# A change to a kernel

A Trainium2 kernel in Tile. Each change is traced through the code before it is run; then its result is given, and at the end why.

## The inputs

The reference program's inputs, by name, type and shape:

~~~text
r_batch_user: int32 [16384, 69]
r_batch_label: int32 [16384, 1]
L0_rec_emb: float32 [100001, 96]
L0_rec_W1: float32 [384, 64]
L0_rec_b1: float32 [64]
L0_rec_a1: float32 [64]
L0_rec_W2: float32 [64, 16]
L0_rec_b2: float32 [16]
L0_rec_W3: float32 [16, 1]
L0_rec_b3: float32 [1]
L0_rec_Wf1: float32 [1056, 200]
L0_rec_bf1: float32 [200]
L0_rec_af1: float32 [200]
L0_rec_Wf2: float32 [200, 80]
L0_rec_bf2: float32 [80]
L0_rec_af2: float32 [80]
L0_rec_Wf3: float32 [80, 1]
L0_rec_bf3: float32 [1]
L0_rec_window: float32 [10, 69]
~~~

## The kernel

This version passes the check below.

~~~python
from contextlib import ExitStack
import numpy as np
import concourse.bass as bass
import concourse.tile as tile
from concourse import mybir
from concourse._compat import with_exitstack
from concourse.masks import make_identity
F32 = mybir.dt.float32
I32 = mybir.dt.int32
U8 = mybir.dt.uint8
AF = mybir.ActivationFunctionType
ALU = mybir.AluOpType
PSUM = bass.MemoryType.PSUM
P = 128
B, F, E, G = 16384, 69, 96, 10
ITEM_NUM = 100000
H1, H2 = 64, 16
D1, D2 = 200, 80
DH = D1 // 2
BLK = 512
NBLK = B // BLK
FM = 64
NTAIL = F - FM
NS = BLK // FM
NMAIN = BLK // NS
NCH = NMAIN + NTAIL
NQ = BLK // P
NT = NCH * 4
NCOL = NT + NQ
NPAIR = NBLK * NCH // 2
S_DICE = float(1.0 / np.sqrt(1.0 + 1e-9))
S_BN = float(1.0 / np.sqrt(1.0 + 1e-5))
POOL_LAG = 9
NIDS = 4
EARLY = 20
CLOSE = 8
ROW_BYTES = 4 * E
SLOT = 3
SP_CHUNKS = [2 * (10 * s + 8) + 1 for s in range(109)]
SP_RING = 4
ACT_CHUNKS = [2 * (8 * s + 11) for s in range(136)]
ACT_RING = 3
ACT_ROWS = 16
ACT_STEPS = -(-P // ACT_ROWS)
SINGLES = SP_CHUNKS + ACT_CHUNKS
NSB = (len(SINGLES) + P - 1) // P
NSEM = 8
RING_BYTES = 4096
def chunk_of(c):
    n, k = divmod(c, NCH)
    if n == NBLK - 1 and k >= EARLY:
        k = NMAIN + k - EARLY if k < EARLY + NTAIL else k - NTAIL
    return n, k
class Pack:
    def __init__(self, **shapes):
        self.places, self.width = {}, 0
        for name, (row, n, m) in shapes.items():
            self.places[name] = slice(row, row + n), slice(self.width, self.width + m)
            self.width += m
    def of(self, tile, name):
        p, c = self.places[name]
        return tile[p, c]
    def fill(self, **values):
        t = np.zeros((P, self.width), np.float32)
        for name, v in values.items():
            p, c = self.places[name]
            t[p, c] = v
        return t
NEAR = Pack(
    W1=(0, E, 4 * H1),
    b1=(E, 1, H1),
    a1=(0, P, 1),
    W2T=(0, H2, 2 * H1),
    W3=(0, H2, 1),
    b2=(0, H2, 1),
    b3=(0, P, 1),
    wtile=(0, P, 2 * G),
)
FAR = Pack(
    wrow=(0, E, NTAIL * G),
    Wf1=(0, E, (G + 1) * D1),
    Wf2=(0, DH, 2 * D2),
    Wf3=(0, D2, 1),
    bf1=(0, DH, 2),
    af1=(0, DH, 2),
    bf2=(0, D2, 1),
    af2=(0, D2, 1),
    bf3=(0, P, 1),
)
@with_exitstack
def rec_kernel(
    ctx: ExitStack,
    tc: tile.TileContext,
    idx0: bass.AP,
    idx: bass.AP,
    emb: bass.AP,
    rows: bass.AP,
    single_rows: bass.AP,
    near: bass.AP,
    far: bass.AP,
    out: bass.AP,
    ring: bass.AP,
):
    nc = tc.nc
    row_bytes = rows.bitcast(U8).rearrange("(o n) k -> o (n k)", o=1)
    const = ctx.enter_context(tc.tile_pool(name="const", bufs=1))
    ipool = ctx.enter_context(tc.tile_pool(name="ipool", bufs=2))
    upool = ctx.enter_context(tc.tile_pool(name="upool", bufs=17))
    tpool = ctx.enter_context(tc.tile_pool(name="tpool", bufs=4))
    ypool = ctx.enter_context(tc.tile_pool(name="ypool", bufs=7))
    rpool = ctx.enter_context(tc.tile_pool(name="rpool", bufs=2))
    bpool = ctx.enter_context(tc.tile_pool(name="bpool", bufs=2))
    xpool = ctx.enter_context(tc.tile_pool(name="xpool", bufs=1))
    def by_field(ap):
        return ap.rearrange("e (s o) -> e s o", o=1).to_broadcast([ap.shape[0], NS, FM])
    ids = {0: const.tile([P, NCOL], I32, name="ids0")}
    nc.sync.dma_start(out=ids[0], in_=idx0)
    def load_ids(n):
        t = ipool.tile([P, NIDS, NCOL], I32, tag="ids", name=f"ids{n}")
        nc.sync.dma_start(out=t.rearrange("p b n -> p (b n)"), in_=idx[(n - 1) // NIDS])
        for k in range(NIDS):
            ids[n + k] = t[:, k, :]
    offsets = const.tile([P, NSB, P], I32, name="offsets")
    nc.sync.dma_start(out=offsets.rearrange("p b r -> p (b r)"), in_=single_rows)
    nc.vector.tensor_scalar(offsets, offsets, 3, None, ALU.mult)
    nc.vector.tensor_scalar(offsets, offsets, 7, None, ALU.logical_shift_left)
    wn = const.tile([P, NEAR.width], F32, name="wn")
    nc.sync.dma_start(out=wn, in_=near)
    wf = const.tile([P, FAR.width], F32, name="wf")
    nc.sync.dma_start(out=wf, in_=far)
    ident = const.tile([P, P], F32, name="ident")
    make_identity(nc, ident)
    w1 = NEAR.of(wn, "W1").rearrange("e (k h) -> e k h", h=H1)
    Cq = const.tile([E + 1, H1], F32, name="Cq")
    nc.vector.tensor_add(Cq[0:E, :], w1[:, 0, :], w1[:, 2, :])
    nc.vector.tensor_copy(Cq[E : E + 1], NEAR.of(wn, "b1"))
    Wp = w1[:, 3, :]
    As = [const.tile([P, NMAIN // 4, H1], F32, name=f"A{i}") for i in range(2)]
    nc.vector.tensor_sub(As[0][0:E, 0, :], w1[:, 1, :], w1[:, 2, :])
    nc.vector.tensor_copy(As[0][0:E, 1:, :], As[0][0:E, 0:1, :].to_broadcast([E, NMAIN // 4 - 1, H1]))
    nc.vector.tensor_copy(As[1][0:E], As[0][0:E])
    A = As[0][0:E, 0, :]
    uTs = [[const.tile([P, 512], F32, name=f"uT{v}_{i}") for i in range(3)] for v in range(4)]
    def ones():
        for i in range(3):
            for v in range(4):
                nc.vector.tensor_copy(
                    uTs[v][i][E:P, :].rearrange("e (s f) -> e s f", f=FM),
                    by_field(ident[E:P, E + v * NS : E + (v + 1) * NS]),
                )
    qTs = []
    for i in range(2):
        t = const.tile([E + 1, BLK], F32, name=f"qT{i}")
        nc.vector.memset(t[E : E + 1, :], 1.0)
        qTs.append(t)
    a1c = NEAR.of(wn, "a1")
    na1c = const.tile([P, 1], F32, name="na1c")
    nc.vector.tensor_scalar(na1c, a1c, -1.0, 1.0, ALU.mult, ALU.add)
    w3 = NEAR.of(wn, "W3")
    w3b = const.tile([H2, E], F32, name="w3b")
    nc.vector.tensor_copy(w3b, w3.to_broadcast([H2, E]))
    b2m = const.tile([H2, P], F32, name="b2m")
    nc.vector.tensor_copy(b2m, NEAR.of(wn, "b2").to_broadcast([H2, P]))
    v2 = const.tile([P, 32], F32, name="v2")
    nc.vector.memset(v2, 0.0)
    vrep = const.tile([P, E], F32, name="vrep")
    bb = const.tile([P, 1], F32, name="bb")
    R = NEAR.of(wn, "wtile")
    wr = FAR.of(wf, "wrow").rearrange("e (f g) -> e f g", g=G)
    wf1 = FAR.of(wf, "Wf1").rearrange("e (k n) -> e k n", n=D1)
    wf2 = FAR.of(wf, "Wf2").rearrange("e (k n) -> e k n", n=D2)
    wf3 = FAR.of(wf, "Wf3")
    bf1c = [FAR.of(wf, "bf1")[:, i : i + 1] for i in range(2)]
    af1c = [FAR.of(wf, "af1")[:, i : i + 1] for i in range(2)]
    bf2c = FAR.of(wf, "bf2")
    af2c = FAR.of(wf, "af2")
    bf3c = FAR.of(wf, "bf3")
    res = const.tile([P, NBLK * NQ], F32, name="res")
    def dice_weights(b, a, name):
        sb, sa, sna = (const.tile(list(b.shape), F32, name=f"{name}_{k}") for k in range(3))
        nc.vector.tensor_scalar_mul(sb, b, S_BN * S_DICE)
        nc.vector.tensor_scalar_mul(sa, a, S_BN)
        nc.vector.tensor_scalar(sna, a, -S_BN, S_BN, ALU.mult, ALU.add)
        return sb, sa, sna
    dice1 = [dice_weights(b, a, f"dice1_{i}") for i, (b, a) in enumerate(zip(bf1c, af1c))]
    dice2 = dice_weights(bf2c, af2c, "dice2")
    with tc.tile_pool(name="prep_ps", bufs=1, space=PSUM) as pps:
        pv = pps.tile([P, E], F32, name="pv")
        nc.tensor.matmul(pv, NEAR.of(wn, "W2T"), w3b, start=True, stop=True)
        nc.vector.tensor_copy(vrep, pv)
        for i in range(2):
            nc.vector.tensor_copy(v2[i * H1 : (i + 1) * H1, i : i + 1], pv[i * H1 : (i + 1) * H1, 0:1])
        pb = pps.tile([P, 1], F32, name="pb")
        nc.tensor.matmul(pb, b2m, w3, start=True, stop=True)
        nc.vector.tensor_add(bb, pb, NEAR.of(wn, "b3"))
    ps_tr = ctx.enter_context(tc.tile_pool(name="ps_tr", bufs=2, space=PSUM))
    ps_h = ctx.enter_context(tc.tile_pool(name="ps_h", bufs=2, space=PSUM))
    ps_x = ctx.enter_context(tc.tile_pool(name="ps_x", bufs=2, space=PSUM))
    ps_acc = ctx.enter_context(tc.tile_pool(name="ps_acc", bufs=1, space=PSUM))
    acc = ps_acc.tile([E, 3, 2, NS, G], F32, tag="acc", name="acc")
    ps_m = ctx.enter_context(tc.tile_pool(name="ps_m", bufs=1, space=PSUM))
    V = const.tile([E, NTAIL, D1], F32, name="V")
    def tail_weights(f):
        nc.vector.tensor_scalar_mul(V[:, f, :], wf1[:, 0, :], wr[:, f, 0:1])
        for g in range(1, G):
            nc.vector.scalar_tensor_tensor(
                V[:, f, :], wf1[:, g, :], wr[:, f, g : g + 1], V[:, f, :], ALU.mult, ALU.add
            )
    def gather(table, dst, index):
        nc.gpsimd.indirect_dma_start(
            out=dst,
            out_offset=None,
            in_=table,
            in_offset=bass.IndirectOffsetOnAxis(ap=index, axis=0),
        )
    places = {}
    class Singles:
        def __init__(self, name, engine, kind, chunks, first, buffers, group):
            self.name, self.engine, self.kind, self.group = name, engine, kind, group
            self.chunks, self.first, self.buffers = chunks, first, buffers
            self.sems = [tc.alloc_semaphore(f"{name}{k}") for k in range(NSEM)]
            self.given = [0] * NSEM
        def load(self, s, start):
            i, stop = self.first + s, min(P, start + self.group)
            _, values = nc.values_load_multi_w_load_instructions(
                offsets[i % P : i % P + 1, i // P, start:stop],
                engines=[self.kind],
                min_val=0,
                max_val=ITEM_NUM * ROW_BYTES,
                skip_runtime_bounds_check_because="offsets of rows of the table",
            )
            self.values = dict(enumerate(values, start))
        def fetch(self, s, start, stop):
            b, k = self.buffers[s % len(self.buffers)], s % NSEM
            for r in range(start, stop):
                if r % self.group == 0:
                    self.load(s, r)
                d = self.engine.dma_start(
                    out=ring[r : r + 1, b], in_=row_bytes[:, bass.ds(self.values[r], ROW_BYTES)]
                ).then_inc(self.sems[k], 16)
                tc.no_tile_sem_insts.add(d.ins.name)
                tc.declare_no_dep(d.ins, group=f"ring{b}", reason="a buffer's readers have waited for its rows")
                fresh.setdefault(b, []).append(d.ins)
            if stop == P:
                for ins in fresh.pop(b):
                    tc.add_to_no_dep_group(f"ring{b}", ins)
                self.given[k] += 16 * P
                places[self.chunks[s]] = b, self.sems[k], self.given[k]
    fresh = {}
    def single(c, t):
        return places.get(c) if t == SLOT else None
    def wait_for_single(c, t):
        if single(c, t):
            nc.tensor.wait_ge(*single(c, t)[1:])
    def read_rows(op, out, u, c, t, other, **how):
        at = single(c, t)
        ins = op(out, ring[:, at[0]].bitcast(F32) if at else u[:, 4 * (c % 2) + t, :], other, **how)
        if at:
            tc.declare_no_dep(ins.ins, group=f"ring{at[0]}", reason="waited for by semaphore")
    def head_gather(n):
        q = bpool.tile([P, NQ, E], F32, tag="q", name=f"q{n}")
        for k in range(NQ):
            gather(emb, q[:, k, :], ids[n][:, NT + k : NT + k + 1])
        return q
    def head_turn(n, q):
        pq = ps_x.tile([E, BLK], F32, tag="x", name=f"pq{n}")
        for k in range(NQ):
            nc.tensor.transpose(pq[:, k * P : (k + 1) * P], q[:, k, :], ident)
        nc.vector.tensor_copy(qTs[n % 2][0:E, 0:BLK], pq)
    def head_rows(n):
        for h in range(2):
            pc = ps_x.tile([P, NMAIN // 8, H1], F32, tag="x", name=f"pc{n}_{h}")
            for k in range(NMAIN // 8):
                x = (h * NMAIN // 8 + k) * 4 * NS
                nc.tensor.matmul(pc[E:P, k, :], qTs[n % 2][:, x : x + 4 * NS], Cq, start=True, stop=True)
            nc.scalar.copy(As[n % 2][E:P, h * NMAIN // 8 : (h + 1) * NMAIN // 8, :], pc[E:P])
    turns = [0] * 4
    def room(k):
        v = k % 4 if k < NMAIN else turns.index(min(turns))
        turns[v] += 1
        return uTs[v][turns[v] % len(uTs[v])]
    def fetch(i, between=None):
        u = upool.tile([P, 8, E], F32, tag="u", name=f"u{i}")
        uT = []
        quT = tpool.tile([E, 2, 512], F32, tag="quT", name=f"quT{i}")
        for j in range(2):
            if j == 1 and between:
                between()
            n, k = chunk_of(2 * i + j)
            ptr = ps_tr.tile([E, 512], F32, tag="tr", name=f"ptr{i}_{j}")
            for t in range(4):
                if single(2 * i + j, t):
                    wait_for_single(2 * i + j, t)
                else:
                    gather(rows, u[:, 4 * j + t, :], ids[n][:, 4 * k + t : 4 * k + t + 1])
                read_rows(nc.tensor.transpose, ptr[:, t * P : (t + 1) * P], u, 2 * i + j, t, ident)
            uT.append(room(k))
            nc.vector.tensor_copy(uT[j][0:E], ptr)
            q = qTs[n % 2][0:E]
            if k < NMAIN:
                nc.vector.tensor_tensor(
                    quT[:, j, :].rearrange("e (s f) -> e s f", f=FM),
                    ptr.rearrange("e (s f) -> e s f", f=FM),
                    by_field(q[:, k * NS : (k + 1) * NS]),
                    ALU.mult,
                )
            else:
                nc.vector.tensor_tensor(quT[:, j, :], ptr, q[:, 0:BLK], ALU.mult)
        return u, uT, quT
    def hidden(i, uT, quT):
        ph = ps_h.tile([P, 512], F32, tag="h", name=f"ph{i}")
        places = [chunk_of(2 * i + j) for j in range(2)]
        sums = [ph[j * H1 : (j + 1) * H1, :] for j in range(2)]
        for (n, k), p in zip(places, sums):
            if k >= NMAIN:
                nc.tensor.matmul(p, Cq, qTs[n % 2], start=True, stop=False)
        for j, ((n, k), p) in enumerate(zip(places, sums)):
            if k < NMAIN:
                nc.tensor.matmul(p, As[n % 2][:, k // 4, :], uT[j], start=True, stop=False)
            else:
                nc.tensor.matmul(p, A, uT[j][0:E], start=False, stop=False)
        for j, p in enumerate(sums):
            nc.tensor.matmul(p, Wp, quT[:, j, :], start=False, stop=True)
        y = ypool.tile([P, 512], F32, tag="y", name=f"y{i}")
        nc.scalar.activation(y, ph, AF.Sigmoid, scale=S_DICE)
        gates[i] = ph
        ys[i] = y
    def product(i):
        ph, y = gates.pop(i), ys[i]
        nc.vector.scalar_tensor_tensor(y, y, na1c, ph, ALU.mult, ALU.mult)
        nc.vector.scalar_tensor_tensor(y, ph, a1c, y, ALU.mult, ALU.add)
    def attend_rows(b, n):
        pr = ps_x.tile([P, 512], F32, tag="x", name=f"prow{b}")[0 : 32 * n]
        for k in range(n):
            nc.tensor.matmul(pr[32 * k : 32 * (k + 1), :], v2, ys[b + k], start=True, stop=True)
        row = rpool.tile([P, 512], F32, tag="row", name=f"row{b}")[0 : 32 * n]
        nc.scalar.copy(row, pr)
        bands[b] = row
    def attend_tail(i, j, y, uT):
        n, k = chunk_of(2 * i + j)
        pa = ps_x.tile([E, 512], F32, tag="x", name=f"pa{i}_{j}")
        nc.tensor.matmul(pa, vrep[j * H1 : (j + 1) * H1, :], y[j * H1 : (j + 1) * H1, :], start=True, stop=True)
        nc.vector.scalar_tensor_tensor(pres[n][:, k - NMAIN, :], pa, bb[0:E], uT[j][0:E], ALU.add, ALU.mult)
    def turn_band(b, n):
        row = bands.pop(b)
        pt = ps_x.tile([P, 4, n, 32], F32, tag="x", name=f"patt{b}")
        for t in range(4):
            nc.tensor.transpose(
                pt[:, t].rearrange("p k j -> p (k j)"), row[:, t * P : (t + 1) * P], ident[0 : 32 * n, 0 : 32 * n]
            )
        turned[b] = pt
    def weigh(b, n):
        pt = turned.pop(b)
        rw = rpool.tile([P, 16, 2, 2 * G], F32, tag="rw", name=f"rw{b}")[:, 0 : 4 * n]
        for j in range(2):
            nc.vector.scalar_tensor_tensor(
                rw[:, :, j, :],
                pt.rearrange("p t k j -> p (t k) j")[:, :, j : j + 1].to_broadcast([P, 4 * n, 2 * G]),
                bb,
                R.rearrange("p (o g) -> p o g", o=1).to_broadcast([P, 4 * n, 2 * G]),
                ALU.add,
                ALU.mult,
            )
        for k in range(n):
            rws[b + k] = rw[:, k::n]
            ys.pop(b + k)
    def pool_sums(i):
        u, rw = us.pop(i), rws.pop(i)
        todo = [(j, *chunk_of(2 * i + j)) for j in range(2)]
        todo = [(j, n, k) for j, n, k in todo if k < NMAIN]
        if not todo:
            return
        pa = acc[:, i % 3]
        for j, n, k in todo:
            for t in range(4):
                read_rows(
                    nc.tensor.matmul,
                    pa[:, j, 2 * t : 2 * t + 2, :].rearrange("e n g -> e (n g)"),
                    u,
                    2 * i + j,
                    t,
                    rw[:, t, j, :],
                    start=True,
                    stop=True,
                )
        accs[i] = pa, todo
    def pool_copy(i):
        if i not in accs:
            return
        pa, todo = accs.pop(i)
        if len(todo) == 2:
            _, n, k = todo[0]
            nc.vector.tensor_copy(
                pooled[n][:, :, k * NS : (k + 2) * NS].rearrange("e g s -> e s g"),
                pa.rearrange("e j s g -> e (j s) g"),
            )
        else:
            j, n, k = todo[0]
            nc.vector.tensor_copy(
                pooled[n][:, :, k * NS : (k + 1) * NS].rearrange("e g s -> e s g"), pa[:, j]
            )
    def dice(x, g, p, b, weights):
        sb, sa, sna = weights
        nc.scalar.activation(g, p, AF.Sigmoid, bias=sb, scale=S_BN * S_DICE)
        nc.scalar.activation(g, g, AF.Identity, bias=sa, scale=sna)
        nc.vector.scalar_tensor_tensor(x, p, b, g, ALU.add, ALU.mult)
    KTOP = G + 1 + NTAIL
    def top1(n, cols, h, part, p1):
        if part == 0:
            banks, tag = (ps_h, "h") if n == NBLK - 1 and cols.start >= BLK // 2 and h == 1 else (ps_m, "m")
            p1 = banks.tile([DH, BLK], F32, tag=tag, name=f"p1_{n}_{h}_{cols.start}")[:, cols]
        for k in range(part * KTOP // 4, (part + 1) * KTOP // 4):
            if k < NTAIL:
                w, x = V[:, k], pres[n][:, k, cols]
            elif k == NTAIL:
                w, x = wf1[:, G], qTs[n % 2][0:E, cols]
            else:
                w, x = wf1[:, k - NTAIL - 1], pooled[n][:, k - NTAIL - 1, cols]
            nc.tensor.matmul(p1, w[:, h * DH : (h + 1) * DH], x, start=(k == 0), stop=(k == KTOP - 1))
        if part < 3:
            return p1
        g1 = xpool.tile([DH, BLK], F32, tag="g1", name=f"g1_{n}_{h}_{cols.start}")[:, cols]
        dice(x1s[n][:, h, cols], g1, p1, bf1c[h], dice1[h])
    def top2(n, cols):
        x2 = xpool.tile([D2, BLK], F32, tag="x2", name=f"x2_{n}_{cols.start}")[:, cols]
        g2 = xpool.tile([DH, BLK], F32, tag="g1", name=f"g2_{n}_{cols.start}")[0:D2, cols]
        p2 = ps_m.tile([D2, BLK], F32, tag="m", name=f"p2_{n}_{cols.start}")[:, cols]
        for i in range(2):
            nc.tensor.matmul(p2, wf2[:, i, :], x1s[n][:, i, cols], start=(i == 0), stop=(i == 1))
        dice(x2, g2, p2, bf2c, dice2)
        return x2
    def top3(n, cols, x2):
        k0, k1 = cols.start // P, cols.stop // P
        p3 = ps_m.tile([P, k1 - k0], F32, tag="m", name=f"p3_{n}_{cols.start}")
        for k in range(k1 - k0):
            nc.tensor.matmul(p3[:, k : k + 1], x2[:, k * P : (k + 1) * P], wf3, start=True, stop=True)
        nc.vector.tensor_scalar(res[:, n * NQ + k0 : n * NQ + k1], p3, bf3c, None, ALU.add)
    def store(n):
        p4 = ps_x.tile([n, P], F32, tag="x", name="p4")
        nc.tensor.transpose(p4, res[:, 0:n], ident)
        r = ypool.tile([P, 512], F32, tag="y", name="r")[0:n, 0:P]
        nc.vector.tensor_copy(r, p4)
        nc.sync.dma_start(out=out[0 : n * P].rearrange("(m p) o -> m (p o)", p=P), in_=r)
    def top3_last(x2):
        p3 = ps_m.tile([1, P], F32, tag="m", name="p3_last")
        nc.tensor.matmul(p3, wf3, x2, start=True, stop=True)
        r = ypool.tile([P, 512], F32, tag="y", name="r1")[0:1, 0:P]
        nc.vector.tensor_scalar(r, p3, bf3c[0:1], None, ALU.add)
        nc.sync.dma_start(out=out[B - P :].rearrange("p o -> o p"), in_=r)
    pooled, pres, x1s, x2s, qs, us, hs, ys, bands, rws, p1s, gates, turned, accs = ({} for _ in range(14))
    def top_steps(n, cols):
        def half(h, part):
            if n not in x1s:
                x1s[n] = xpool.tile([DH, 2, BLK], F32, tag="x1", name=f"x1_{n}")
            p1s[n] = top1(n, cols, h, part, p1s.get(n))
        steps = [lambda h=h, part=part: half(h, part) for h in range(2) for part in range(4)]
        steps.append(lambda: x2s.__setitem__(n, top2(n, cols)))
        if n * BLK + cols.stop < B:
            steps.append(lambda: top3(n, cols, x2s.pop(n)))
        else:
            steps.append(lambda: top3_last(x2s.pop(n)))
        return steps
    def rows_of(b, n):
        return lambda: attend_rows(b, n)
    def spread_of(b, n):
        def work():
            turn_band(b, n)
            weigh(b, n)
        return work
    def pool_of(k):
        def work():
            pool_sums(k)
            pool_copy(k)
        return work
    def hidden_of(k):
        def work():
            hidden(k, *hs[k])
            product(k)
        return work
    def sums_of(k):
        return lambda: hidden(k, *hs[k])
    def product_of(k):
        return lambda: product(k)
    def tails_of(k):
        def work():
            uT = hs.pop(k)[0]
            for j in range(2):
                if chunk_of(2 * k + j)[1] >= NMAIN:
                    attend_tail(k, j, ys[k], uT)
        return work
    def fetch_of(k, between=()):
        def work():
            for j in range(2):
                n = chunk_of(2 * k + j)[0]
                if n not in pooled:
                    pooled[n] = bpool.tile([E, G, BLK], F32, tag="pooled", name=f"pooled{n}")
                    pres[n] = xpool.tile([E, NTAIL, BLK], F32, tag="pre", name=f"pre{n}")
            u, uT, quT = fetch(k, lambda: [w() for w in between])
            us[k], hs[k] = u, (uT, quT)
        return work
    plan = {}
    def at(step, *work):
        plan.setdefault(step, []).extend(work)
    by_sync = Singles("sp", nc.sync, mybir.EngineType.SP, SP_CHUNKS, 0, range(SP_RING), 32)
    for s, m in enumerate(SP_CHUNKS):
        at(max(0, m // 2 - 6), lambda s=s: by_sync.fetch(s, 0, P))
    by_scalar = Singles(
        "act",
        nc.scalar,
        mybir.EngineType.Activation,
        ACT_CHUNKS,
        len(SP_CHUNKS),
        range(SP_RING, SP_RING + ACT_RING),
        2 * ACT_ROWS,
    )
    turn = {}
    for s, m in enumerate(ACT_CHUNKS):
        for k in range(ACT_STEPS):
            turn.setdefault(m // 2 - 2 - ACT_STEPS + k, []).append((s, k * ACT_ROWS, min(P, (k + 1) * ACT_ROWS)))
    def scalar_rows(i):
        for s, start, stop in turn.get(i, []):
            by_scalar.fetch(s, start, stop)
    c = NPAIR - CLOSE
    e = c - CLOSE
    for i in range(e):
        if i >= 7 and i % 4 == 3 and i < e - 1:
            at(i, rows_of(i - 7, 4))
        if i >= 4:
            at(i, tails_of(i - 4))
        if i >= 8 and i % 4 == 0:
            at(i, lambda b=i - 8: turn_band(b, 4))
        if i >= 2:
            at(i, sums_of(i - 2))
        at(i, lambda i=i: scalar_rows(i))
        pools = [] if i < POOL_LAG else [i - POOL_LAG]
        if i == e - 2:
            pools.append(i - POOL_LAG + 1)
        elif i == e - 1:
            pools = [i - POOL_LAG + 1]
        at(i, *[lambda k=k: pool_sums(k) for k in pools])
        if i >= 3:
            at(i, product_of(i - 3))
        at(i, *[lambda k=k: pool_copy(k) for k in ([] if i <= POOL_LAG else [i - POOL_LAG - 1, i - POOL_LAG][: 1 + (i == e - 1)])])
        if i == e - 2:
            at(i, rows_of(c - 16, 4))
        elif i == e - 1:
            at(i, lambda: turn_band(c - 16, 4))
        at(i, fetch_of(i))
        if i >= 8 and i % 4 == 0:
            at(i, lambda b=i - 8: weigh(b, 4))
        elif i == e - 1:
            at(i, lambda: weigh(c - 16, 4))
    at(e, product_of(e - 3), lambda: pool_copy(e - POOL_LAG), tails_of(e - 4))
    for i in range(e, c):
        if (i - 3) % 4 == 3:
            at(i, rows_of(i - 6, 4))
        at(i, tails_of(i - 3))
        if (i - 4) % 4 == 3:
            at(i, spread_of(i - 7, 4))
        at(i, hidden_of(i - 2), lambda i=i: scalar_rows(i))
        for k in {0: (-16, -15), 1: (-14,), 2: (-13,), 3: (-12, -11), 4: (-10, -9), 7: (-8, -7)}.get(i - e, ()):
            at(i, pool_of(c + k))
        at(i, fetch_of(i))
    at(c, pool_of(c - 6), pool_of(c - 5), tails_of(c - 3), hidden_of(c - 2), fetch_of(c))
    at(c + 1, tails_of(c - 2), hidden_of(c - 1), fetch_of(c + 1))
    at(c + 2, rows_of(c - 4, 4), tails_of(c - 1), hidden_of(c), spread_of(c - 4, 4), pool_of(c - 4), fetch_of(c + 2))
    at(c + 3, pool_of(c - 3), pool_of(c - 2), hidden_of(c + 1), fetch_of(c + 3, [hidden_of(c + 2)]))
    at(c + 4, pool_of(c - 1), fetch_of(c + 4, [hidden_of(c + 3)]))
    at(c + 5, rows_of(c, 4), spread_of(c, 4), pool_of(c), fetch_of(c + 5, [hidden_of(c + 4)]))
    at(c + 6, pool_of(c + 1), pool_of(c + 2), fetch_of(c + 6, [hidden_of(c + 5)]))
    at(c + 7, pool_of(c + 3), rows_of(c + 4, 2), fetch_of(c + 7, [spread_of(c + 4, 2), hidden_of(c + 6)]))
    for n in range(NBLK):
        first, end = n * NCH // 2, ((n + 1) * NCH - 1) // 2
        if n > 0:
            if n % NIDS == 1:
                at(max(0, first - 50), lambda n=n: load_ids(n))
            at(first - 14, lambda n=n: qs.__setitem__(n, head_gather(n)))
            at(first - 11, lambda n=n: head_turn(n, qs.pop(n)))
            at(first - 9, lambda n=n: head_rows(n))
        if n < NBLK - 2:
            for s, work in enumerate(top_steps(n, slice(0, BLK))):
                at(end + POOL_LAG + 4 + s, work)
        elif n == NBLK - 2:
            for s, work in enumerate(top_steps(n, slice(0, BLK))):
                at(end + POOL_LAG + 1 + s // 2, work)
    for f in range(NTAIL):
        at(2 + 2 * f, lambda f=f: tail_weights(f))
    quarter = [top_steps(NBLK - 1, slice(r * P, (r + 1) * P)) for r in range(NQ)]
    for s, step in enumerate([1, 1, 1, 2, 2, 2, 2, 3, 3, 3]):
        at(c - 8 + step, quarter[0][s])
    for s, step in enumerate([5, 5, 5, 5, 6, 6, 6, 6, 7, 9]):
        at(c - 8 + step, quarter[1][s])
    d = NPAIR
    at(d, pool_of(c + 4), hidden_of(c + 7), pool_of(c + 5), *quarter[2][0:4], rows_of(c + 6, 2), quarter[2][4])
    at(d, spread_of(c + 6, 2), *quarter[2][5:8], pool_of(c + 6), quarter[2][8], pool_of(c + 7))
    at(d, quarter[2][9], quarter[3][0], lambda: store(B // P - 1), *quarter[3][1:])
    with tc.manual_schedule():
        qs[0] = head_gather(0)
        head_turn(0, qs.pop(0))
        head_rows(0)
        ones()
        for i in range(NPAIR + 1):
            for work in plan.pop(i, []):
                work()
    assert not plan
def kernel(**inputs):
    import concourse.bacc as bacc
    from concourse.bass_utils import run_bass_kernel_spmd
    x = {k.removeprefix("L0_rec_").removeprefix("r_"): np.asarray(v) for k, v in inputs.items()}
    user = x["batch_user"].reshape(NBLK, BLK, F)
    main = user[:, :, :FM].reshape(NBLK, NMAIN * 4, P).transpose(0, 2, 1)
    tail = user[:, :, FM:].reshape(NBLK, NQ, P, NTAIL).transpose(0, 2, 3, 1).reshape(NBLK, P, NTAIL * NQ)
    labels = x["batch_label"].reshape(NBLK, NQ, P).transpose(0, 2, 1)
    window = x["window"]
    wtile = np.zeros((2, FM, 2, G), np.float32)
    for n in range(2):
        wtile[n, :, n, :] = window[:, :FM].T
    ids = np.concatenate([main, tail, labels], axis=2)
    groups = np.concatenate([ids[1:], ids[:1]], axis=0).reshape(-1, NIDS, P, NCOL)
    def side_by_side(a, n):
        return a.reshape(n, -1, a.shape[1]).transpose(1, 0, 2).reshape(-1, n * a.shape[1])
    singles = np.zeros((P, NSB, P), np.int32)
    for s, m in enumerate(SINGLES):
        n, k = chunk_of(m)
        singles[s % P, s // P] = ids[n][:, 4 * k + SLOT]
    arrays = {
        "idx0": ids[0],
        "idx": groups.transpose(0, 2, 1, 3).reshape(-1, P, NIDS * NCOL),
        "emb": x["emb"],
        "rows": np.concatenate([x["emb"][:ITEM_NUM], np.zeros((1, E), np.float32)], axis=0),
        "single_rows": singles.reshape(P, -1),
        "near": NEAR.fill(
            W1=side_by_side(x["W1"], 4),
            b1=x["b1"],
            a1=np.tile(x["a1"], 2)[:, None],
            W2T=np.tile(x["W2"].T, 2),
            W3=x["W3"],
            b2=x["b2"][:, None],
            b3=x["b3"],
            wtile=wtile.reshape(P, 2 * G),
        ),
        "far": FAR.fill(
            wrow=window[:, FM:].T.reshape(-1),
            Wf1=side_by_side(x["Wf1"], G + 1),
            Wf2=side_by_side(x["Wf2"], 2),
            Wf3=x["Wf3"],
            bf1=x["bf1"].reshape(2, DH).T,
            af1=x["af1"].reshape(2, DH).T,
            bf2=x["bf2"][:, None],
            af2=x["af2"][:, None],
            bf3=x["bf3"],
        ),
    }
    arrays = {f"in_{k}": np.ascontiguousarray(v) for k, v in arrays.items()}
    nc = bacc.Bacc("TRN2", target_bir_lowering=False, num_devices=1, dynamic_dma_scratch_size=RING_BYTES)
    args = [
        nc.dram_tensor(k, v.shape, mybir.dt.from_np(v.dtype), kind="ExternalInput").ap() for k, v in arrays.items()
    ]
    out = nc.dram_tensor("out_0", (B, 1), F32, kind="ExternalOutput").ap()
    ring = nc.alloc_sbuf_tensor("ring", [P, SP_RING + ACT_RING, ROW_BYTES], U8).ap()
    with tile.TileContext(nc) as tc:
        rec_kernel(tc, *args, out, ring)
    r = run_bass_kernel_spmd(nc, [arrays], core_ids=[0])
    return r.results[0]["out_0"]
~~~

## The check

Each version is built for the chip and then run in the instruction-level simulator with its race detector on. The run must end, and the outputs must be finite and agree with the reference within bounds. A version can fail by a data race, a semaphore race, a deadlock, NaN or inf, wrong values, a read of memory that it has not written, or a refusal by the build. The simulator fills memory that was never written with NaN and refuses most reads of bytes that still belong to an earlier tile. Tile gives a tile its slot at its first write; tiles of one tag take their slots in the order in which the code first writes them, while other ready work may be reordered; a deadlock over slots is found when the kernel is built. The race detector takes semaphore waits and drains, with what follows from them, as order. Queue order serves between TensorE's matmuls and transposes, except in the row-tile case below; on another engine it does not order a compute instruction's write after an earlier compute instruction's read, whatever the distance. It also counts as data races, when nothing orders them, two engines on one PSUM bank and 32-partition quadrant, reads included; two matmuls from different row tiles of one tiling mode into one bank and quadrant; and two Pool instructions in which different Q7 cores both read or both write the same 16 partitions, the cores being counted from each operand's start partition. A wait on an engine's compute instruction covers its earlier compute instructions. Most reads of SBUF or PSUM bytes last written under another tensor's name are refused, padding included.

## Change 1, to the kernel above

~~~diff
--- before.py
+++ after.py
@@ -30,7 +30,7 @@
 NPAIR = NBLK * NCH // 2
 S_DICE = float(1.0 / np.sqrt(1.0 + 1e-9))
 S_BN = float(1.0 / np.sqrt(1.0 + 1e-5))
-POOL_LAG = 9
+POOL_LAG = 10
 NIDS = 4
 EARLY = 20
 CLOSE = 8
@@ -46,10 +46,16 @@
 NSB = (len(SINGLES) + P - 1) // P
 NSEM = 8
 RING_BYTES = 4096
+TAIL_AT = [48 + 5 * f for f in range(NTAIL)]
 def chunk_of(c):
     n, k = divmod(c, NCH)
-    if n == NBLK - 1 and k >= EARLY:
-        k = NMAIN + k - EARLY if k < EARLY + NTAIL else k - NTAIL
+    if n == NBLK - 1:
+        if k >= EARLY:
+            k = NMAIN + k - EARLY if k < EARLY + NTAIL else k - NTAIL
+    elif k in TAIL_AT:
+        k = NMAIN + TAIL_AT.index(k)
+    else:
+        k -= sum(at < k for at in TAIL_AT)
     return n, k
 class Pack:
     def __init__(self, **shapes):
@@ -193,12 +199,15 @@
         pb = pps.tile([P, 1], F32, name="pb")
         nc.tensor.matmul(pb, b2m, w3, start=True, stop=True)
         nc.vector.tensor_add(bb, pb, NEAR.of(wn, "b3"))
-    ps_tr = ctx.enter_context(tc.tile_pool(name="ps_tr", bufs=2, space=PSUM))
+    ps_tr = ctx.enter_context(tc.tile_pool(name="ps_tr", bufs=4, space=PSUM))
     ps_h = ctx.enter_context(tc.tile_pool(name="ps_h", bufs=2, space=PSUM))
-    ps_x = ctx.enter_context(tc.tile_pool(name="ps_x", bufs=2, space=PSUM))
+    ps_x = ctx.enter_context(tc.tile_pool(name="ps_x", bufs=1, space=PSUM))
     ps_acc = ctx.enter_context(tc.tile_pool(name="ps_acc", bufs=1, space=PSUM))
-    acc = ps_acc.tile([E, 3, 2, NS, G], F32, tag="acc", name="acc")
-    ps_m = ctx.enter_context(tc.tile_pool(name="ps_m", bufs=1, space=PSUM))
+    shared = ps_acc.tile([P, 512], F32, tag="shared", name="shared")
+    sets = shared[0:E, 0:320].rearrange("e (k j s g) -> e k j s g", k=2, j=2, g=G)
+    def place(b, n):
+        start = 320 + 32 * (b // 4 % 5) + 8 * (b % 4)
+        return shared[:, start : start + 8 * n].rearrange("p (t k j) -> p t k j", t=4, j=2)
     V = const.tile([E, NTAIL, D1], F32, name="V")
     def tail_weights(f):
         nc.vector.tensor_scalar_mul(V[:, f, :], wf1[:, 0, :], wr[:, f, 0:1])
@@ -267,8 +276,8 @@
         for k in range(NQ):
             nc.tensor.transpose(pq[:, k * P : (k + 1) * P], q[:, k, :], ident)
         nc.vector.tensor_copy(qTs[n % 2][0:E, 0:BLK], pq)
-    def head_rows(n):
-        for h in range(2):
+    def head_rows(n, halves=(0, 1)):
+        for h in halves:
             pc = ps_x.tile([P, NMAIN // 8, H1], F32, tag="x", name=f"pc{n}_{h}")
             for k in range(NMAIN // 8):
                 x = (h * NMAIN // 8 + k) * 4 * NS
@@ -329,28 +338,17 @@
         ph, y = gates.pop(i), ys[i]
         nc.vector.scalar_tensor_tensor(y, y, na1c, ph, ALU.mult, ALU.mult)
         nc.vector.scalar_tensor_tensor(y, ph, a1c, y, ALU.mult, ALU.add)
-    def attend_rows(b, n):
-        pr = ps_x.tile([P, 512], F32, tag="x", name=f"prow{b}")[0 : 32 * n]
-        for k in range(n):
-            nc.tensor.matmul(pr[32 * k : 32 * (k + 1), :], v2, ys[b + k], start=True, stop=True)
-        row = rpool.tile([P, 512], F32, tag="row", name=f"row{b}")[0 : 32 * n]
-        nc.scalar.copy(row, pr)
-        bands[b] = row
+    def attend(i, b, n):
+        out = place(b, n)
+        for t in range(4):
+            nc.tensor.matmul(out[:, t, i - b, :], ys[i][:, t * P : (t + 1) * P], v2[:, 0:2], start=True, stop=True)
     def attend_tail(i, j, y, uT):
         n, k = chunk_of(2 * i + j)
         pa = ps_x.tile([E, 512], F32, tag="x", name=f"pa{i}_{j}")
         nc.tensor.matmul(pa, vrep[j * H1 : (j + 1) * H1, :], y[j * H1 : (j + 1) * H1, :], start=True, stop=True)
         nc.vector.scalar_tensor_tensor(pres[n][:, k - NMAIN, :], pa, bb[0:E], uT[j][0:E], ALU.add, ALU.mult)
-    def turn_band(b, n):
-        row = bands.pop(b)
-        pt = ps_x.tile([P, 4, n, 32], F32, tag="x", name=f"patt{b}")
-        for t in range(4):
-            nc.tensor.transpose(
-                pt[:, t].rearrange("p k j -> p (k j)"), row[:, t * P : (t + 1) * P], ident[0 : 32 * n, 0 : 32 * n]
-            )
-        turned[b] = pt
     def weigh(b, n):
-        pt = turned.pop(b)
+        pt = place(b, n)
         rw = rpool.tile([P, 16, 2, 2 * G], F32, tag="rw", name=f"rw{b}")[:, 0 : 4 * n]
         for j in range(2):
             nc.vector.scalar_tensor_tensor(
@@ -370,7 +368,7 @@
         todo = [(j, n, k) for j, n, k in todo if k < NMAIN]
         if not todo:
             return
-        pa = acc[:, i % 3]
+        pa = sets[:, i % 2]
         for j, n, k in todo:
             for t in range(4):
                 read_rows(
@@ -407,7 +405,7 @@
     KTOP = G + 1 + NTAIL
     def top1(n, cols, h, part, p1):
         if part == 0:
-            banks, tag = (ps_h, "h") if n == NBLK - 1 and cols.start >= BLK // 2 and h == 1 else (ps_m, "m")
+            banks, tag = (ps_tr, "tr") if n == NBLK - 1 and h == 1 else (ps_x, "x")
             p1 = banks.tile([DH, BLK], F32, tag=tag, name=f"p1_{n}_{h}_{cols.start}")[:, cols]
         for k in range(part * KTOP // 4, (part + 1) * KTOP // 4):
             if k < NTAIL:
@@ -424,14 +422,14 @@
     def top2(n, cols):
         x2 = xpool.tile([D2, BLK], F32, tag="x2", name=f"x2_{n}_{cols.start}")[:, cols]
         g2 = xpool.tile([DH, BLK], F32, tag="g1", name=f"g2_{n}_{cols.start}")[0:D2, cols]
-        p2 = ps_m.tile([D2, BLK], F32, tag="m", name=f"p2_{n}_{cols.start}")[:, cols]
+        p2 = ps_x.tile([D2, BLK], F32, tag="x", name=f"p2_{n}_{cols.start}")[:, cols]
         for i in range(2):
             nc.tensor.matmul(p2, wf2[:, i, :], x1s[n][:, i, cols], start=(i == 0), stop=(i == 1))
         dice(x2, g2, p2, bf2c, dice2)
         return x2
     def top3(n, cols, x2):
         k0, k1 = cols.start // P, cols.stop // P
-        p3 = ps_m.tile([P, k1 - k0], F32, tag="m", name=f"p3_{n}_{cols.start}")
+        p3 = shared[:, 480 + NQ * (n % 2) + k0 : 480 + NQ * (n % 2) + k1]
         for k in range(k1 - k0):
             nc.tensor.matmul(p3[:, k : k + 1], x2[:, k * P : (k + 1) * P], wf3, start=True, stop=True)
         nc.vector.tensor_scalar(res[:, n * NQ + k0 : n * NQ + k1], p3, bf3c, None, ALU.add)
@@ -442,12 +440,12 @@
         nc.vector.tensor_copy(r, p4)
         nc.sync.dma_start(out=out[0 : n * P].rearrange("(m p) o -> m (p o)", p=P), in_=r)
     def top3_last(x2):
-        p3 = ps_m.tile([1, P], F32, tag="m", name="p3_last")
+        p3 = ps_x.tile([1, P], F32, tag="x", name="p3_last")
         nc.tensor.matmul(p3, wf3, x2, start=True, stop=True)
         r = ypool.tile([P, 512], F32, tag="y", name="r1")[0:1, 0:P]
         nc.vector.tensor_scalar(r, p3, bf3c[0:1], None, ALU.add)
         nc.sync.dma_start(out=out[B - P :].rearrange("p o -> o p"), in_=r)
-    pooled, pres, x1s, x2s, qs, us, hs, ys, bands, rws, p1s, gates, turned, accs = ({} for _ in range(14))
+    pooled, pres, x1s, x2s, qs, us, hs, ys, rws, p1s, gates, accs = ({} for _ in range(12))
     def top_steps(n, cols):
         def half(h, part):
             if n not in x1s:
@@ -461,12 +459,12 @@
             steps.append(lambda: top3_last(x2s.pop(n)))
         return steps
     def rows_of(b, n):
-        return lambda: attend_rows(b, n)
+        def work():
+            for k in range(n):
+                attend(b + k, b, n)
+        return work
     def spread_of(b, n):
-        def work():
-            turn_band(b, n)
-            weigh(b, n)
-        return work
+        return lambda: weigh(b, n)
     def pool_of(k):
         def work():
             pool_sums(k)
@@ -523,34 +521,30 @@
     c = NPAIR - CLOSE
     e = c - CLOSE
     for i in range(e):
-        if i >= 7 and i % 4 == 3 and i < e - 1:
-            at(i, rows_of(i - 7, 4))
         if i >= 4:
             at(i, tails_of(i - 4))
-        if i >= 8 and i % 4 == 0:
-            at(i, lambda b=i - 8: turn_band(b, 4))
         if i >= 2:
             at(i, sums_of(i - 2))
         at(i, lambda i=i: scalar_rows(i))
-        pools = [] if i < POOL_LAG else [i - POOL_LAG]
-        if i == e - 2:
-            pools.append(i - POOL_LAG + 1)
-        elif i == e - 1:
-            pools = [i - POOL_LAG + 1]
-        at(i, *[lambda k=k: pool_sums(k) for k in pools])
+        for k in [i - 5] if i < e - 1 else [i - 5, i - 4]:
+            if k >= 0:
+                at(i, lambda k=k: attend(k, k - k % 4, 4))
         if i >= 3:
             at(i, product_of(i - 3))
-        at(i, *[lambda k=k: pool_copy(k) for k in ([] if i <= POOL_LAG else [i - POOL_LAG - 1, i - POOL_LAG][: 1 + (i == e - 1)])])
-        if i == e - 2:
-            at(i, rows_of(c - 16, 4))
+        if i < e - 2:
+            if i >= POOL_LAG:
+                at(i, lambda k=i - POOL_LAG: pool_sums(k))
+            if i > POOL_LAG:
+                at(i, lambda k=i - POOL_LAG - 1: pool_copy(k))
+        else:
+            for k in {2: (-13, -12), 1: (-11, -10)}[e - i]:
+                at(i, lambda k=k: pool_copy(e + k), lambda k=k: pool_sums(e + k + 1))
+        at(i, fetch_of(i))
+        if i >= 9 and (i - 9) % 4 == 0:
+            at(i, lambda b=i - 9: weigh(b, 4))
         elif i == e - 1:
-            at(i, lambda: turn_band(c - 16, 4))
-        at(i, fetch_of(i))
-        if i >= 8 and i % 4 == 0:
-            at(i, lambda b=i - 8: weigh(b, 4))
-        elif i == e - 1:
-            at(i, lambda: weigh(c - 16, 4))
-    at(e, product_of(e - 3), lambda: pool_copy(e - POOL_LAG), tails_of(e - 4))
+            at(i, lambda: weigh(e - 8, 4))
+    at(e, product_of(e - 3), lambda: pool_copy(e - 9), tails_of(e - 4))
     for i in range(e, c):
         if (i - 3) % 4 == 3:
             at(i, rows_of(i - 6, 4))
@@ -574,15 +568,14 @@
         if n > 0:
             if n % NIDS == 1:
                 at(max(0, first - 50), lambda n=n: load_ids(n))
-            at(first - 14, lambda n=n: qs.__setitem__(n, head_gather(n)))
-            at(first - 11, lambda n=n: head_turn(n, qs.pop(n)))
-            at(first - 9, lambda n=n: head_rows(n))
-        if n < NBLK - 2:
-            for s, work in enumerate(top_steps(n, slice(0, BLK))):
-                at(end + POOL_LAG + 4 + s, work)
-        elif n == NBLK - 2:
-            for s, work in enumerate(top_steps(n, slice(0, BLK))):
-                at(end + POOL_LAG + 1 + s // 2, work)
+            at(first - 16, lambda n=n: qs.__setitem__(n, head_gather(n)))
+            at(first - 13, lambda n=n: head_turn(n, qs.pop(n)))
+            at(first - 11, lambda n=n: head_rows(n, [0]))
+            at(first - 9, lambda n=n: head_rows(n, [1]))
+        steps = [12, 12, 13, 13, 15, 15, 16, 16, 18, 20] if n < NBLK - 2 else [12, 12, 13, 13, 14, 14, 14, 14, 18, 19]
+        if n < NBLK - 1:
+            for step, work in zip(steps, top_steps(n, slice(0, BLK))):
+                at(end + step, work)
     for f in range(NTAIL):
         at(2 + 2 * f, lambda f=f: tail_weights(f))
     quarter = [top_steps(NBLK - 1, slice(r * P, (r + 1) * P)) for r in range(NQ)]
~~~

### Trace

1. The hunks, in order.
 - `POOL_LAG` goes from 9 to 10.
 - `TAIL_AT` = [48, 53, 58, 63, 68]; `chunk_of` spreads the tail chunks of blocks 0 to 30. Block 31 keeps tails at positions 20 to 24.
 - PSUM: `ps_tr` 2 to 4 banks, `ps_x` 2 to 1, `ps_m` removed, `acc` replaced by one `shared` bank holding `sets`, `place` and the top3 columns.
 - `head_rows` takes halves.
 - `attend_rows` and `turn_band` become `attend`, straight into `shared`; `weigh` reads `place`.
 - `pool_sums` uses two sets.
 - `top1` and `top2` move to tag "x", and in the last block h=1 moves to "tr". `top3` goes to `shared`, `top3_last` to "x".
 - Dictionaries shrink and the `rows_of`/`spread_of` wrappers change to match.
 - The main loop's attend, pool and weigh steps are retimed.
 - The steps of head work and top work are retimed.

2. Constants: NCH=69, NPAIR=1104, c=1096, e=1088. PSUM banks: 4+2+1+1=8, with `prep_ps` closed before these pools open. The space fits exactly.

3. Is `chunk_of` a bijection? Position 47 gives 47, 48 gives 64, 49 gives 48, 67 gives 67-4=63, 68 gives 68. The host builds `singles` with the same function. When both members of a pair are main chunks they are consecutive, so the two-chunk form of `pool_copy` holds. Closed.

4. Columns of `shared`: `sets` needs 2*2*8*10=320. `place` starts at 320+32*(b//4%5)+8*(b%4), at most 480 at its end. Top3 takes 480 to 487. For b=1100 and n=2 the range is 320..336, and b=1102 gives 336..352. There is no overlap. Every matmul here has `start=True, stop=True` and nothing accumulates, so clearing the bank's bits does no harm: the Trainium skill's PSUM page says only bits are cleared, not data.

5. Can VectorE reads and TensorE writes collide in that bank? All these accesses name the one tile `shared`, and Tile serializes two engines on one bank within a tensor. The operands are K=128, or K=80 for top3, which all need the full row tile. Closed by the single tile.

6. Attend arithmetic: `ys[i][:, t*P:(t+1)*P]` is [128,128], `v2[:, 0:2]` is [128,2], so the output is [128,2]: the same values as columns 0 and 1 of the old transposed band. `weigh` merges (t k) with stride 2, which is legal.

7. Timing of attend, weigh and pool. product(k) is at step k+3, attend(k) at k+5, weigh(b) at b+9 and pool_sums(b) at b+10. At 1087 the attends are 1082 and 1083, then weigh(1080). Pool copies run 1075, 1076 at step 1086, 1077, 1078 at 1087, and 1079 at 1088. Sums reach 1079 at 1087 and `pool_of` starts at 1080. The sets alternate and each is copied before its next write. Closed.

8. `uTs` reuse: is a tail's uT overwritten before `attend_tail`? In block 0 the tail at chunk 48 takes v0; the next v0 uses are 49, 54 and 59, the last overwriting in pair 29, while attend_tail(24) is at step 28. The tail at 68 (pair 34) is overwritten by chunk 77 (pair 38); at step 38 `tails_of(34)` precedes `fetch_of(38)`. Closed by that list order.

9. Ring buffers: an ACT buffer's pair 8s+11 is pooled at 8s+21 and refilled from 8s+25. An SP buffer's pair 10s+8 is pooled at 10s+18 and refilled at 10s+42. Both keep slack.

10. Tag "x" now has one bank, so a user open across steps must not meet another. For n<30, `p1` h=0 is open from end+12 to end+13 and h=1 from end+15 to end+16. The next block's first tails come about 24 pairs after its start, and its head work at first-16 to first-9 is finished by then. The head of block n+2 starts near end+18 with `head_gather` (no PSUM) and `head_turn` about three steps later. top2 at end+18 opens and closes in one step. No crossing.

11. Block 30: first=1035, end=(31*69-1)//2=1069. The list is `[12, 12, 13, 13, 14, 14, 14, 14, 18, 19]`. So h=0 runs at steps 1081 and 1082, and all four parts of h=1 at step 1083. Is there a tail between? `tails_of(1078)` at 1082 covers chunks 2156 and 2157, block 31 positions 17 and 18, both main. h=0 is not crossed.

12. Step 1083 has `tails_of(1079)`, from `at(i, tails_of(i - 4))`. Chunk 2159 = 31*69+20 is position 20 of block 31, a tail (k=64). So `attend_tail(1079, 1)` writes `pa` in tag "x", then writes `pres[31][:, 0, :]` by `scalar_tensor_tensor`. That is the first write of `pre31`, tag "pre", in `xpool` with `bufs=1`.

13. When is `pre30` released? `top1` reads `pres[n][:, k, cols]` for k<5: k=0..3 in part 0 and k=4 in part 1, for both h. The last reads are h=1 part 0 and part 1 at step 1083. `plan` extends lists in call order, and the main loop's `at` calls come before `for n in range(NBLK)`. Thus within 1083 the tail comes first and the h=1 parts come last.
 Before the change, h=1 parts 0 and 1 were at end+10+2=1081, two steps before the first tail write.

14. Could reordering save it? `p1_30_1` is also tag "x", since `n == NBLK - 1` is false. `pa1079_1` is first written earlier in code order, and tag "x" has one slot. `pa` is freed only once the VectorE instruction has read it; that instruction needs the "pre" slot; the slot needs the h=1 matmuls of block 30; those need the "x" slot that `pa` holds. The cycle closes on slots alone, whatever else is moved. Earlier blocks avoid it: block n+1's first tail is written about 28 steps after its start, well past end+15.

15. The remaining end: quarter 0 holds "x" over steps 1089 and 1090, when `rows_of` no longer uses "x" and pairs 1086 and 1087 have no tails. No further fault appears there.

16. Ranking: layout, bank sharing and retimed pooling hold. The `pre31`/`pre30` cycle through the single "x" bank at step 1083 exists on every schedule and would be met while slots are assigned at build, before any simulated race or value. The forecast is a deadlock.

Verdict before the run: it deadlocks (chance of passing: 4 in 100).

### Result

The version deadlocked.

~~~text
DeadlockException: Deadlock detected!
Tile pre31_163132 (needed by I-165379, InstTensorScalarPtr from kernel.py::349) is waiting for a slot of tag 'pre' of pool 'xpool' (bufs=1); all of that tag's slots are held by pre30_158108.
Tile p1_30_1_0_165523 (needed by I-165524, InstMatmult from kernel.py::417) is waiting for a slot of tag 'x' of pool 'ps_x' (bufs=1); all of that tag's slots are held by pa1079_1_165377.
Tile u1093_166430 (needed by I-166435, InstDMACopy from kernel.py::219) is waiting for a slot of tag 'u' of pool 'upool' (bufs=17); all of that tag's slots are held by u1074_164046, u1075_164189, u1076_164261, u1077_164404, u1078_164485, u1079_164622, u1082_165325, u1083_165485, u1084_165588, u1085_165737, u1086_165827, u1087_165979, u1088_166058, u1089_166119, u1090_166207, u1091_166298, u1092_166381.
If the tiles on a line above must be live at the same time, raise bufs= for their tag or give some of them another tag.
  line 654, in kernel: with tile.TileContext(nc) as tc:
~~~

## Trying a fix

Steps 12 to 14 found this cycle: `pre31` waits for `pre30`, `p1_30_1` for the "x" bank of `pa1079_1`, and the full `u` slots follow. All of block 30's h=1 must precede step 1083. The final `store` also takes "x" inside quarter 3's open h=0, the same slip.

~~~diff
--- before.py
+++ after.py
@@ -573,5 +573,5 @@
             at(first - 11, lambda n=n: head_rows(n, [0]))
             at(first - 9, lambda n=n: head_rows(n, [1]))
-        steps = [12, 12, 13, 13, 15, 15, 16, 16, 18, 20] if n < NBLK - 2 else [12, 12, 13, 13, 14, 14, 14, 14, 18, 19]
+        steps = [12, 12, 13, 13, 15, 15, 16, 16, 18, 20] if n < NBLK - 2 else [11, 11, 12, 12, 13, 13, 13, 13, 18, 19]
         if n < NBLK - 1:
             for step, work in zip(steps, top_steps(n, slice(0, BLK))):
@@ -587,5 +587,5 @@
     at(d, pool_of(c + 4), hidden_of(c + 7), pool_of(c + 5), *quarter[2][0:4], rows_of(c + 6, 2), quarter[2][4])
     at(d, spread_of(c + 6, 2), *quarter[2][5:8], pool_of(c + 6), quarter[2][8], pool_of(c + 7))
-    at(d, quarter[2][9], quarter[3][0], lambda: store(B // P - 1), *quarter[3][1:])
+    at(d, quarter[2][9], lambda: store(B // P - 1), *quarter[3])
     with tc.manual_schedule():
         qs[0] = head_gather(0)
~~~

Block 30's h=0 now runs at 1080 and 1081 and all of h=1 at 1082, before `pa1079_1`. Its last main pair, 1068, is copied at 1079, so every pooled column is ready. `store` takes "x" between closed users, after top3 has filled column 126 of `res`. No tile or bank is added. The remaining risk is a hidden ordering fault in the shared bank or another retimed step. Chance of passing: 84 in 100.

The patched version passed the check.

The run passed, so both deadlock risks are absent from the patched version, which was not run on a chip. The patch cures the fault for the check. Half 0 of block 30 still spans two steps, and all of h=1 now falls in step 1082 instead of behind the tail in step 1083. That h=1 "must precede step 1083" asks too much: this cycle needs `p1_30_1` to wait behind `pa1079_1`, so work placed before the tail within step 1083, or another slot for "pre", would break it too; neither was run. The `store` hunk was not run alone, so its need is not proven; giving `p4` the tag "tr" would also remove that crossing.

## Why change 1 failed

The rule that one tag's tiles are first written in code order comes from the check's slot text, and the message names who holds each slot; a slot frees only after its tile's last use, here its last reader. The passing kernel carried the same tail at 1083, but ran h=1 parts 0 and 1 at 1081, in the separate tag "m", so neither half of the cycle could form.

On a chip. The build stops while the instructions are being ordered, so no program exists and nothing reaches a chip.

The trace in hindsight. The cause is the one forecast. Steps 12 to 14 decide it: step 11 puts h=1 at 1083 and step 12 puts the tail there too.

Step 15, "No further fault appears there", leaves out a crossing: `quarter[3][0]` opens a tile in "x", and `store` then asks for `p4` in that tag before parts 1 to 3 of the same half. Whether other work could be moved to free it was not run, since the build stopped earlier. The patched version runs `store` before `quarter[3][0]` and lacks that crossing.

The patched version keeps the shared bank, two sets and retimed pooling, so those doubts in steps 4 to 9 are settled for the check.

To carry over. When a change moves open accumulators into a one-slot tag, list in plan order each tile that opens between them or before their last part, and follow what its reader waits for, including another one-slot tag such as "pre" whose old tile those accumulators still read.
